# A change to a kernel

A Trainium2 kernel in raw Bass. Each change is traced through the code before it is run; then its result is given, and at the end why.

## The inputs

From the reference program:

~~~python
kernel_name = 'mk_seq_postln_d2_jaxref_r8_99eb1a'
~~~

The reference program's inputs, by name, type and shape:

~~~text
L0_attn_x: float32 [2, 1024, 128]
L0_attn_Wq: float32 [512, 128]
L0_attn_Wk: float32 [512, 128]
L0_attn_Wv: float32 [1024, 128]
L0_attn_Wg: float32 [1024, 128]
L0_attn_Wo: float32 [128, 1024]
L0_attn_gn_weight: float32 [1024]
L0_attn_gn_bias: float32 [1024]
L0_ffn_norm1_w: float32 [128]
L0_ffn_norm2_w: float32 [128]
L0_ffn_Wq: float32 [128, 128]
L0_ffn_Wdkv: float32 [64, 128]
L0_ffn_Wuk: float32 [128, 64]
L0_ffn_Wuv: float32 [128, 64]
L0_ffn_Wo: float32 [128, 128]
L0_ffn_ln_g: float32 [64]
L0_ffn_ln_b: float32 [64]
L0_ffn_gate_w: float32 [4, 128]
L0_ffn_gate_b: float32 [4]
L0_ffn_W1: float32 [4, 512, 128]
L0_ffn_b1: float32 [4, 512]
L0_ffn_W2: float32 [4, 128, 512]
L0_ffn_b2: float32 [4, 128]
L1_attn_Wq: float32 [128, 128]
L1_attn_bq: float32 [128]
L1_attn_Wk: float32 [128, 128]
L1_attn_bk: float32 [128]
L1_attn_Wv: float32 [128, 128]
L1_attn_bv: float32 [128]
L1_attn_Wo: float32 [128, 128]
L1_ffn_weight: float32 [128, 128]
~~~

## The kernel

This version passes the check below. Parts that the changes do not touch are left out, as marked.

~~~python
from contextlib import ExitStack
from itertools import accumulate
import concourse.bass as bass
from concourse import mybir
import numpy as np
F32 = mybir.dt.float32
BF16 = mybir.dt.bfloat16
I32 = mybir.dt.int32
U32 = mybir.dt.uint32
ALU = mybir.AluOpType
ACT = mybir.ActivationFunctionType
AX = mybir.AxisListType
P = 128
B, T = 2, 1024
NT = T // P
NTILE = B * NT
RH, RD, RV = 8, 64, 128
AH, AD = 16, 8
HG = 4
NG = AH // HG
NS = 3
VROWS, VW = 32, AD + 1
KV = 64
NE, HID = 4, 512
EM = HID // P
PARTS = 3
HALF = 64
Q_OF, K_OF = (0, 0, 0, 1, 1, 1, 2), (0, 1, 2, 0, 1, 2, 0)
NPROD = len(Q_OF)
SROWS = NPROD * AD
MROWS = SROWS + PARTS
EROWS = MROWS + 2
# ... lines 33 to 36 left out
C = 512
# ... lines 38 to 42 left out
PROBS = 3
# ... lines 44 to 59 left out
    slots = [2 * (s % 4) + s // 4 for s in range(RH)]
# ... lines 61 to 94 left out
    k_rows, q_rows = np.ones((EROWS - SROWS, 2, T), dtype=f), np.zeros((2, 2, 2, C), dtype=f)
# ... lines 96 to 110 left out
    slots = [2 * (s % 4) + s // 4 for s in range(RH)]
# ... lines 112 to 119 left out
    gn = np.stack([a["L0_attn_gn_weight"], a["L0_attn_gn_bias"]])
# ... lines 121 to 145 left out
        self.tensor, self.words, self.at, self.most = tensor, words, 0, 0
    def tile(self, *shape, dtype=F32, rows=P):
        n = int(np.prod(shape))
        words = n if dtype != BF16 else (n + 1) // 2
        a = self.tensor[0:rows, self.at:self.at + words]
        self.at += words
        self.most = max(self.most, self.at)
        assert self.at <= self.words, (self.at, self.words)
        if dtype != F32:
            a = a.bitcast(dtype)
        if len(shape) == 1:
            return a
        names = " ".join("abcde"[:len(shape)])
        sizes = {k: s for k, s in zip("abcde", shape)}
        return a.rearrange(f"p ({names}) -> p {names}", **sizes)
def build(nc, d, out, phases=5):
    ctx = ExitStack()
    with ctx:
        words = 52000
        A = Arena(ctx.enter_context(nc.sbuf_tensor("arena", [P, words], F32)), words)
        PS = ctx.enter_context(nc.psum_tensor("banks", [P, 8, 512], F32))
        def sem(name):
            return ctx.enter_context(nc.semaphore(name))
        def bank(b):
            return PS[:, b, :]
        def pair(q):
            return PS[:, 2 * q:2 * q + 2, :].rearrange("p b n -> p (b n)")
        q_dram = nc.dram_tensor("q_products", [2, B, P, NPROD, T], BF16, kind="Internal").ap()
        k_dram = nc.dram_tensor("k_products", [2, B, P, NPROD, T], BF16, kind="Internal").ap()
        xs_dram = [nc.dram_tensor(f"sorted_rows_{b}", [SORTED * P, P + 1], F32, kind="Internal").ap() for b in range(B)]
        ys_dram = [nc.dram_tensor(f"expert_rows_{b}", [T + SORTED * P, P], F32, kind="Internal").ap() for b in range(B)]
        X = A.tile(NTILE, P)
        ident = A.tile(P)
        masks = A.tile(12, P, dtype=BF16)
        identb = masks[:, 9, :]
        stats = A.tile(NTILE, 6)
        mv = A.tile(NTILE, 2)
# ... lines 183 to 189 left out
        wqk, wv, wg = A.tile(2 * RH * RD), A.tile(RH * RV), A.tile(RH * RV)
        wo = A.tile(RH, P)
        gn = A.tile(2, RH)
# ... lines 193 to 196 left out
        XT = A.tile(NTILE, P)
# ... lines 198 to 207 left out
        oc = [A.tile(RH, P) for _ in range(2)]
        wmean, gvar, grs, gnt = A.tile(RH), A.tile(RH), A.tile(RH), A.tile(2, RH)
        osq = A.tile(RH, P)
        on = A.tile(RH, P)
        sig = A.tile(RH, P)
        ga = A.tile(RH, P)
        uu = A.tile(RH, P)
# ... lines 215 to 236 left out
        lat, latT = [A.tile(QT, KV) for _ in range(2)], [A.tile(C, rows=KV) for _ in range(2)]
        raw = [[A.tile(C) for _ in range(2)] for _ in range(2)]
        group_end = A.at
        A.at = common_end
# ... lines 241 to 248 stand in the diff
        tsum, tsc, thalf = A.tile(1), A.tile(1), A.tile(1)
        ones = A.tile(P)
        t_xT = A.tile(NTILE, P)
# ... lines 252 to 258 left out
        A.at = table_at
        w1 = [A.tile(HID) for _ in range(W1S)]
        assert A.at <= group_at
        A.at = group_at
        xs, hsT, hid = A.tile(SORTED, P + 1), A.tile(SORTED * P), [A.tile(HID) for _ in range(2)]
        hn = A.tile(NT, P + 1)
        assert A.at <= group_end
        A.at = latent_at
# ... lines 267 to 269 left out
        A.at = pick_at
# ... lines 271 to 285 left out
        qk_done, rot_muls, rot_ready = sem("qk_done"), sem("rot_muls"), sem("rot_ready")
# ... lines 287 to 289 left out
        sc_done, sc_masked = sem("sc_done"), sem("sc_masked")
        delta_done, state_dec, state_ready = sem("delta_done"), sem("state_dec"), sem("state_ready")
        wv_centred, o_done, o_kept = sem("wv_centred"), sem("o_done"), sem("o_kept")
        o_squared, var_summed = sem("o_squared"), sem("var_summed")
        o_rstd, o_normed = sem("o_rstd"), sem("o_normed")
        g_done, g_silu = sem("g_done"), sem("g_silu")
        onT_done, onT_affine, u_ready = sem("onT_done"), sem("onT_affine"), sem("u_ready")
        y_done, y_added = sem("y_done"), sem("y_added")
# ... lines 298 to 305 left out
        use_full, use_emptied = sem("bank7_full"), sem("bank7_emptied")
        part_stored = [[sem(f"{w}_parts_stored_{c}") for c in range(2)] for w in "qk"]
        PART_DMAS = (3, 3)
        pj = {k: sem("p_" + k) for k in ("q_full", "q_part0", "q_rem", "q_part1", "q_part2",
                                         "k_full", "k_part0", "k_rem", "k_part1", "k_part2")}
        counts = {}
        def chain(eng, s):
            def link(ins):
                counts[s.name] = counts.get(s.name, 0) + 1
                ins.then_inc(s, 1)
                eng.wait_ge(s, counts[s.name])
            return link
        def barrier(eng, n):
            eng.drain().then_inc(phase_end, 1)
            eng.wait_ge(phase_end, 4 * n)
# ... lines 321 to 329 left out
        def root_of(eng, link, y, v, tmp):
            link(eng.tensor_tensor(y, v, epst[:, 1:2].to_broadcast(list(v.shape)), ALU.pow))
            link(eng.tensor_tensor(tmp, y, y, ALU.mult))
            link(eng.tensor_tensor(tmp, tmp, v, ALU.mult))
            link(eng.tensor_scalar(tmp, tmp, -0.5, 1.5, ALU.mult, ALU.add))
            return eng.tensor_tensor(y, y, tmp, ALU.mult)
        def heads(a, n=RH):
            return a.rearrange("p (h v) -> p h v", h=n)
        def spread(a, n, w):
            return a.unsqueeze(2).to_broadcast([P, n, w])
        def statistics(v_, link, lo, hi):
# ... lines 341 to 343 left out
            for i in range(lo, hi):
                ins = v_.bn_aggr(mv[:, i, :], stats[:, i, :])
            link(ins)
# ... lines 347 to 352 stand in the diff
        def first_of(m):
            return NT - 1 + QT * m
        USES = {(first_of(m) + i // 2, i % 2): (kind, m) for m in range(2)
                for i, kind in enumerate("T A Q S L K KS V".split())}
# ... lines 357 to 391 left out
        def latents_scaled(m):
            c = m % 2
            for t in range(QT):
# ... lines 395 to 400 stand in the diff
            return e_.tensor_tensor(rem[w][m % 2], kq[w][m % 2], parts[w][m % 2][:, 0, :], ALU.subtract)
        def part1(w, m):
            return nc.scalar.activation(parts[w][m % 2][:, 1, :], rem[w][m % 2], ACT.Copy)
# ... lines 404 to 407 left out
        def _(sp):
            sp.dma_start(ident, d["c_ident"]).then_inc(load["x_first"], 16)
            x_in = d["x"].rearrange("(n p) d -> p n d", p=P)
            sp.dma_start(X[:, 0:4, :], x_in[:, 0:4, :]).then_inc(load["x_first"], 16)
# ... lines 412 to 418 left out
            sp.dma_start(wg, d["r_wg"]).then_inc(load["gv"], 16)
            sp.dma_start(decay, d["c_decay"].rearrange("p s t -> p (s t)")).then_inc(load["rest"], 16)
            sp.dma_start(gchunk, d["c_gchunk"].rearrange("p s t -> p (s t)")).then_inc(load["rest"], 16)
            sp.dma_start(wo, d["r_wo"]).then_inc(load["wo"], 16)
            sp.dma_start(gn, d["r_gn"]).then_inc(load["wo"], 16)
            sp.dma_start(masks.rearrange("p m q -> p (m q)").bitcast(F32), d["c_mask"].rearrange("p m q -> p (m q)")) \
              .then_inc(load["mask"], 16)
            for t, name in ((tab_cos, "c_kcos"), (tab_sin, "c_ksin"), (wq2, "k_wq"), (wdkv, "k_wdkv"),
                            (wuk2, "k_wuk"), (wuv, "k_wuv"), (wout, "k_wo"), (norms, "k_norm"), (lnp, "k_ln"),
                            (token, "c_token")):
# ... lines 429 to 437 stand in the diff
                for k in range(4):
                    i = 4 * q + k
                    ins = nc.tensor.transpose(bank(2 + q)[:, k * P:(k + 1) * P], X[:, i, :], ident)
# ... lines 441 to 465 left out
                    ins = nc.tensor.matmul(bk, wuk2[:, ("K", "KS").index(kind), :], latT[c], start=True, stop=True)
# ... lines 467 to 471 left out
            pe.wait_ge(load["x_first"], 32)
# ... lines 473 to 479 stand in the diff
                    pe.wait_ge(rot_ready, n + 1)
                    ready(pe, y_added, n - 2)
                    ready(pe, state_ready, n)
# ... lines 483 to 499 left out
                if this:
# ... lines 501 to 510 left out
                    for p4 in range(4):
                        for par in range(2):
                            rows = slice(par * RD, (par + 1) * RD)
# ... lines 514 to 517 left out
                if 0 <= i < NTILE:
                    if n == 1:
                        pe.wait_ge(load["gv"], 32)
                    if n + 1 < NTILE:
# ... lines 522 to 531 stand in the diff
                    if last:
                        nc.tensor.matmul(bank(6)[:, 0:P], ident, ident, start=True, stop=True).then_inc(delta_done, 1)
# ... lines 534 to 541 left out
                if this:
                    ready(pe, state_ready, n)
                    if not first:
                        for p4 in range(4):
                            for par in range(2):
                                rows = slice(par * RD, (par + 1) * RD)
                                nc.tensor.matmul(bank(2 + par)[:, p4 * P:(p4 + 1) * P], qkT[rows, p4, :],
                                                 state[(n - 1) % 2][rows, p4 * P:(p4 + 1) * P],
                                                 start=(p4 == 0), stop=False, skip_group_check=True)
                    pe.wait_ge(sc_masked, n + 1)
                    for s in range(RH):
# ... lines 553 to 587 stand in the diff
                    c = (n + 1) % NT
                    qk3 = pair(0).rearrange("p (g e) -> p g e", e=RD // 2)
                    qk4 = pair(0).rearrange("p (h z e) -> p h z e", h=2 * RH, z=2)
# ... lines 591 to 599 left out
                    v_.tensor_tensor(rot[(n + 1) % 2][:, 512:1024], rc[:, 512:1024], rs[:, 512:1024],
                                     ALU.add).then_inc(k_rotated, 1)
                if n == -1:
                    dve.wait_ge(load["gv"], 32)
# ... lines 604 to 626 stand in the diff
                        v_.tensor_copy(state[n % 2], bank(6)).then_inc(state_ready, 1)
                    elif n % NT < NT - 1:
                        dve.wait_ge(state_dec, n + 1)
# ... lines 630 to 642 stand in the diff
                        t = slice(QT * m, QT * (m + 1))
                        link(v_.tensor_scalar(rstd[:, t], mv[:, t, 1], 1e-5, None, ALU.add))
# ... lines 645 to 648 left out
                    if n == at:
                        pos = USE[at, 1]
                        dve.wait_ge(use_emptied, pos + 1)
                        latents_statted(link, m).then_inc(lat_statted, 1)
                        dve.wait_ge(lat_statted, m + 1)
                    if n == at + 1:
# ... lines 655 to 668 stand in the diff
            link = chain(pool, pool_step)
# ... lines 670 to 676 stand in the diff
                    ready(pool, state_ready, n)
                    if n % NT:
# ... lines 679 to 692 stand in the diff
                        pool.wait_ge(lat_statted, m + 1)
                        latents_rooted(link, m).then_inc(lat_rooted, 1)
                if n + 1 < NTILE:
# ... lines 696 to 702 left out
                    g_.tensor_tensor(heads(kd[m % 2]), heads(rot[m % 2][:, 512:1024]), spread(gk, RH, RD),
                                     ALU.mult).then_inc(rot_ready, 1)
                for m in range(2):
                    at = first_of(m)
                    if n == at + 2:
                        if m == 0:
                            pool.wait_ge(load2, 160)
                        pool.wait_ge(use_emptied, USE[at + 1, 1] + 1)
                        rotated(link, 0, m).then_inc(pj["q_full"], 1)
# ... lines 712 to 718 stand in the diff
            link = chain(act, act_step)
            for q in range(4):
                act.wait_ge(xT_done, q + 1)
                s_.activation(XT[:, 4 * q:4 * q + 4, :], bank(2 + q).rearrange("p (k t) -> p k t", k=4),
                              ACT.Copy).then_inc(xT_copied, 1)
            def empty_bank7(n, slot):
# ... lines 725 to 740 left out
                elif kind in ("K", "KS"):
                    parted(act, "k_full", m - 1)
                    ins = s_.activation(raw[1][("K", "KS").index(kind)], bk, ACT.Copy)
                else:
                    ins = s_.activation(V[:, 0, QT * c:QT * (c + 1), :, 0:AD].rearrange("p t h e -> p (t h) e"),
# ... lines 746 to 772 stand in the diff
                    s_.activation(vv[n % 2].rearrange("p s t -> p (s t)"), pair(1), ACT.Copy).then_inc(v_copied, 1)
                empty_bank7(n, 0)
                for m in range(2):
                    at = first_of(m)
                    if n == at + 3:
# ... lines 778 to 800 stand in the diff
        bias_scaled = sem("bias_scaled")
        av_cleared = sem("av_cleared")
# ... lines 803 to 805 left out
        stack = [sem(f"stack_loaded_{k}") for k in range(NS)]
        stack_late = [sem(f"late_queries_loaded_{k}") for k in range(NS)]
        mrow = [sem(f"max_rows_loaded_{k}") for k in range(2)]
        ones_loaded = sem("ones_loaded")
        ring_full, ring_dve, ring_act = sem("ring_full"), sem("ring_used_by_dve"), sem("ring_used_by_act")
        score_done, exp_done, av_done = sem("score_done"), sem("exp_done"), sem("av_done")
        o_copied, mx_ready, m_split = sem("o_copied"), sem("mx_ready"), sem("m_split")
# ... lines 813 to 817 left out
# ... lines 818 to 825 stand in the diff
# ... lines 826 to 836 left out
        def queries(m, kt):
# ... lines 838 to 843 stand in the diff
                return CROSS - 7 + (u - CROSS) // 2
            return max(u - LEADS[1], CROSS - 7 + NT // 2)
        def experts_of(b):
# ... lines 847 to 858 left out
            for c, k in enumerate((one, two)):
                at += [(end + 4 + d + c, (kind, k)) for d, kind in (
                    (0, "scale"), (1, "D"), (2, "q"), (2, "k"), (6, "v"))]
                at += [(end + 4 + d + c, (x + kind, 4 + k)) for d, kind in (
# ... lines 863 to 878 stand in the diff
# ... lines 879 to 926 left out
        def attention():
# ... lines 928 to 930 left out
            def _(sp):
# ... lines 932 to 988 left out
                def fetch_rows(b):
                    sp.wait_ge(ys_put[b], 16 * SORTED)
                    sp.wait_ge(x_summed, 2 * b)
                    rows = ys_dram[b][0:T].rearrange("(t p) o -> p t o", p=P)
# ... lines 993 to 995 left out
                def load_all(n):
                    load_stack(n, 0)
                    load_stack(n, 1)
# ... lines 999 to 1007 left out
# ... lines 1008 to 1017 stand in the diff
# ... lines 1018 to 1046 left out
            def _(pool):
# ... lines 1048 to 1054 stand in the diff
                        parted(pool, "qk"[w] + "_part0", k - 2)
                        rotated(link, w, k).then_inc(pj["qk"[w] + "_full"], 1)
                    elif kind == "ln3":
# ... lines 1058 to 1064 left out
                    elif kind == "split":
# ... lines 1066 to 1076 left out
                        for i in range(PARTS):
                            rows = Qs[n % NS][SROWS + i:SROWS + i + HALF + 1:HALF, c].rearrange("r x (j q) -> r (x j) q", q=P)
# ... lines 1079 to 1123 left out
                        g_.tensor_copy(parts[1][k % 2][:, 0, :], kq[1][k % 2]).then_inc(pj["k_part0"], 1)
                    elif kind == "k_part1":
                        parted(pool, "k_rem", k)
                        g_.tensor_copy(parts[1][k % 2][:, 1, :], rem[1][k % 2]).then_inc(pj["k_part1"], 1)
# ... lines 1128 to 1137 left out
            def _(pe):
# ... lines 1139 to 1141 left out
                for kind, k in order():
                    if kind in RINGED:
                        r = place[kind, k]
# ... lines 1145 to 1151 stand in the diff
                        k_ = n % NS
                        causal = m < BLOCKS
                        if x == 0 and j == 0:
                            if c:
                                pe.wait_ge(stack_late[k_], 16 * LATE_DMAS * (n // NS + 1))
                            else:
                                pe.wait_ge(stack[k_], 16 * STACK_DMAS * (n // NS + 1))
# ... lines 1159 to 1162 left out
                        first = ring_bank(r)
                        qc, qo = qt // QT, qt % QT * P
                        for par in range(2):
                            rows = slice(HALF * par, HALF * par + SROWS)
# ... lines 1167 to 1170 left out
                        for z, (one, two) in enumerate(terms):
                            for par in range(2):
                                rows = slice(HALF * par, HALF * (par + 1))
# ... lines 1174 to 1206 left out
                    elif kind == "M":
                        pe.wait_ge(mx_ready, k + 1)
                        nc.tensor.transpose(bk[0:MAXIMA, 0:P], mx[k % 2][:, 0, :], ident).then_inc(ring_full, 1)
                    elif kind == "S":
                        s, x = k
                        m, kt = us[s]
# ... lines 1213 to 1219 stand in the diff
                        lo, hi = queries(m, kt)
                        o = lo - c * C
                        diag = m < BLOCKS and kt // QT == c
# ... lines 1223 to 1229 stand in the diff
                                ins.then_inc(score_done, 1)
# ... lines 1231 to 1237 stand in the diff
                    elif kind == "V":
# ... lines 1239 to 1242 left out
                        if x == 0:
                            if u == 0:
                                pe.wait_ge(av_cleared, 1)
# ... lines 1246 to 1343 left out
                        nc.tensor.matmul(bk, wqkv[:, "qk".index(kind), :], hT1[k % 2], start=True, stop=True) \
# ... lines 1345 to 1369 left out
            def _(act):
# ... lines 1371 to 1387 stand in the diff
                        s_.activation(twp, tw, ACT.Abs, accum_out=tsum).then_inc(t_abs, 1)
                    elif kind == "V":
                        u, x = k
                        m, kt = us[u]
                        if x == 1 and kt == tiles(m) - 1:
# ... lines 1393 to 1395 left out
                            s_.activation(osb[:, m % 2, :], bank(AV_BANK), ACT.Copy).then_inc(o_copied, 1)
# ... lines 1397 to 1481 left out
                    elif kind in ("L", "R") and k >= B:
                        act.wait_ge(x2_shift if kind == "L" else t_shift, k - B + 1)
                        for i in range(QT * k + QT // 2, QT * (k + 1)):
                            ins = s_.activation(X[:, i, :], X[:, i, :], ACT.Identity, scale=newt[:, 1, i:i + 1],
                                                bias=shift[:, i:i + 1])
                        ins.then_inc(x2_late if kind == "L" else t_late, 1)
                    elif kind == "q_part0":
# ... lines 1489 to 1493 left out
                        part0(0, k).then_inc(pj["q_part0"], 1)
                    elif kind == "q_part1":
                        parted(act, "q_rem", k)
                        part1(0, k).then_inc(pj["q_part1"], 1)
            @block.vector
            def _(dve):
                v_ = nc.vector
                link = chain(dve, dve_step)
# ... lines 1502 to 1515 stand in the diff
                        width = min(C, (qt + 1) * P - kc * C) if m < BLOCKS else C
                        two_banks = PS[:, ring_bank(r):ring_bank(r) + 2, 0:width]
                        of = mx[m % 2][:, kc, :].rearrange("p (r y j) -> p r y j", r=2, j=QT)[:, :, x, qt % QT]
                        v_.tensor_reduce(of, two_banks, AX.X, ALU.max).then_inc(ring_dve, 1)
# ... lines 1520 to 1676 left out
                    elif kind == "L":
# ... lines 1678 to 1685 left out
                        for i in range(lo, lo + QT // 2 if k >= B else hi):
                            ins = v_.tensor_scalar(X[:, i, :], X[:, i, :], mv[:, i, 0:1], newt[:, 1, i:i + 1],
# ... lines 1688 to 1700 stand in the diff
                for q in range(B):
# ... lines 1702 to 1707 left out
            def _(sp):
                rows = out.rearrange("(n p) d -> p n d", p=P)
# ... lines 1710 to 1733 left out
~~~

## The check

Each version is built for the chip and then run in the instruction-level simulator with its race detector on. The run must end, and the outputs must be finite and agree with the reference within bounds. A version can fail by a data race, a semaphore race, a deadlock, NaN or inf, wrong values, a read of memory that it has not written, or a refusal by the build. The simulator fills memory that was never written with NaN and refuses most reads of bytes that still belong to an earlier tile.

## Change 1, to the kernel above

~~~diff
--- before.py
+++ after.py
@@ -241,8 +241,8 @@
         Pr = [A.tile(HG, C) for _ in range(PROBS)]
         assert A.at <= stacks_at
         A.at = stacks_at
-        Qs = [A.tile(2, 2, C, dtype=BF16) for _ in range(NS)]
-        Ks = [A.tile(2, T, dtype=BF16) for _ in range(NS)]
+        slots = [(A.tile(2, 2, C, dtype=BF16), A.tile(2, T, dtype=BF16)) for _ in range(NS)]
+        Qs, Ks = zip(*slots[1:], slots[0])
         assert A.at <= outputs_at
         A.at = outputs_at
         tw, twp, twn = A.tile(P), A.tile(P), A.tile(P)
@@ -347,6 +347,9 @@
         def parted(eng, kind, m):
             if m >= 0:
                 eng.wait_ge(pj[kind], m + 1)
+        def ready(e, s, n):
+            if n >= 1:
+                e.wait_ge(s, n)
         def stored_wait(eng, w, i):
             if i >= 2:
                 eng.wait_ge(part_stored[w][i % 2], 16 * PART_DMAS[w] * (i // 2))
@@ -395,6 +398,69 @@
                 ins = nc.vector.tensor_scalar(lat[c][:, t, :], lat[c][:, t, :], lmv[c][:, t, 0:1], lrs[c][:, t:t + 1],
                                               ALU.subtract, ALU.mult)
             return ins
+        def gate_product(pe, i):
+            for s in range(RH):
+                ins = nc.tensor.matmul(bank(s // 4)[:, (s % 4) * P:(s % 4 + 1) * P],
+                                       wg[:, s * P:(s + 1) * P], XT[:, i, :], start=True, stop=True)
+            ins.then_inc(g_done, 1)
+        def project_out(pe, i):
+            pe.wait_ge(u_ready, i + 1)
+            ready(pe, y_added, i)
+            ready(pe, use_emptied, sum(at <= (i + 2, 1) for at in USES))
+            for s in range(RH):
+                ins = nc.tensor.matmul(bank(7)[:, 0:P], uu[:, s, :], wo[:, s, :],
+                                       start=(s == 0), stop=(s == RH - 1))
+            ins.then_inc(y_done, 1)
+        def turn_normed(pe, i):
+            pe.wait_ge(o_normed, i + 1)
+            pe.wait_ge(sc_masked, min(i + 2, NTILE))
+            for s in range(RH):
+                ins = nc.tensor.transpose(bank(4 + s // 4)[:, (s % 4) * P:(s % 4 + 1) * P], on[:, s, :], ident)
+            ins.then_inc(onT_done, 1)
+        def keep_output(act, i):
+            act.wait_ge(o_done, i + 1)
+            ready(act, o_normed, i - 1)
+            nc.scalar.activation(oc[i % 2].rearrange("p s t -> p (s t)"), pair(1), ACT.Copy).then_inc(o_kept, 1)
+            act.wait_ge(o_kept, i + 1)
+            ready(act, var_summed, i)
+            nc.scalar.activation(osq, oc[i % 2], ACT.Square).then_inc(o_squared, 1)
+        def affine(act, i):
+            act.wait_ge(onT_done, i + 1)
+            ready(act, u_ready, i)
+            for s in range(RH):
+                ins = nc.scalar.activation(ga[:, s, :], bank(4 + s // 4)[:, (s % 4) * P:(s % 4 + 1) * P],
+                                           ACT.Identity, scale=gn[:, 0, s:s + 1], bias=gn[:, 1, s:s + 1])
+            ins.then_inc(onT_affine, 1)
+        def open_gate(act, i):
+            act.wait_ge(g_done, i + 1)
+            ready(act, u_ready, i)
+            nc.scalar.activation(sig.rearrange("p s t -> p (s t)"), pair(0), ACT.Silu).then_inc(g_silu, 1)
+        def sum_squares(dve, i):
+            dve.wait_ge(o_squared, i + 1)
+            ready(dve, o_rstd, i)
+            nc.vector.tensor_reduce(gvar, osq, AX.X, ALU.add).then_inc(var_summed, 1)
+        def gated(dve, i):
+            dve.wait_ge(onT_affine, i + 1)
+            dve.wait_ge(g_silu, i + 1)
+            ready(dve, y_done, i)
+            nc.vector.tensor_tensor(uu, ga, sig, ALU.mult).then_inc(u_ready, 1)
+        def normalise(dve, i):
+            dve.wait_ge(o_rstd, i + 1)
+            ready(dve, onT_done, i)
+            nc.vector.tensor_tensor(on, oc[i % 2], spread(grs, RH, P), ALU.mult).then_inc(o_normed, 1)
+        def add_output(dve, link, i):
+            v_ = nc.vector
+            dve.wait_ge(y_done, i + 1)
+            v_.tensor_tensor(X[:, i, :], bank(7)[:, 0:P], X[:, i, :], ALU.add).then_inc(y_added, 1)
+            dve.wait_ge(y_added, i + 1)
+            link(v_.bn_stats(stats[:, i, :], X[:, i, :]))
+            link(v_.bn_aggr(mv[:, i, :], stats[:, i, :]))
+        def group_root(pool, link, i):
+            g_ = nc.gpsimd
+            pool.wait_ge(var_summed, i + 1)
+            link(g_.tensor_scalar(gvar, gvar, 1.0 / RV, 1e-5, ALU.mult, ALU.add))
+            ready(pool, o_normed, i)
+            root_of(g_, link, grs, gvar, gnt[:, 0, :]).then_inc(o_rstd, 1)
         def part0(w, m):
             return nc.scalar.activation(parts[w][m % 2][:, 0, :], kq[w][m % 2], ACT.Copy)
         def remainder(e_, w, m):
@@ -429,9 +495,6 @@
                 sp.dma_start(t, d[name]).then_inc(load2, 16)
             for b in range(B):
                 sp.dma_start(xs_dram[b], d["c_pads"]).then_inc(xs_cleared, 16)
-        def ready(e, s, n):
-            if n >= 1:
-                e.wait_ge(s, n)
         @block.tensor
         def _(pe):
             def turn_x(q):
@@ -473,7 +536,7 @@
             turn_x(0)
             pe.wait_ge(load["qk"], 80)
             pe.wait_ge(xT_copied, 1)
-            for n in range(-1, NTILE + 2):
+            for n in range(-1, NTILE):
                 this = 0 <= n < NTILE
                 first, last = n % NT == 0, n % NT == NT - 1
                 if this:
@@ -522,10 +585,7 @@
                         pe.wait_ge(rot_muls, n + 2)
                     else:
                         pe.wait_ge(g_silu, i)
-                    for s in range(RH):
-                        ins = nc.tensor.matmul(bank(s // 4)[:, (s % 4) * P:(s % 4 + 1) * P],
-                                               wg[:, s * P:(s + 1) * P], XT[:, i, :], start=True, stop=True)
-                    ins.then_inc(g_done, 1)
+                    gate_product(pe, i)
                 use_bank7(n, 1)
                 if this:
                     pe.wait_ge(v_copied, n + 1)
@@ -553,35 +613,19 @@
                         ins = nc.tensor.matmul(bank(2 + s // 4)[:, (s % 4) * P:(s % 4 + 1) * P], sm[:, s, :],
                                                vv[n % 2][:, s, :], start=first, stop=True, skip_group_check=not first)
                     ins.then_inc(o_done, 1)
-                i = n - 2
-                if 0 <= i < NTILE:
-                    pe.wait_ge(u_ready, i + 1)
-                    ready(pe, y_added, i)
-                    ready(pe, use_emptied, sum(at <= (n, 1) for at in USES))
-                    for s in range(RH):
-                        ins = nc.tensor.matmul(bank(7)[:, 0:P], uu[:, s, :], wo[:, s, :],
-                                               start=(s == 0), stop=(s == RH - 1))
-                    ins.then_inc(y_done, 1)
-                i = n - 1
-                if 0 <= i < NTILE:
-                    pe.wait_ge(o_normed, i + 1)
-                    pe.wait_ge(sc_masked, min(n + 1, NTILE))
-                    for s in range(RH):
-                        ins = nc.tensor.transpose(bank(4 + s // 4)[:, (s % 4) * P:(s % 4 + 1) * P], on[:, s, :], ident)
-                    ins.then_inc(onT_done, 1)
-            barrier(pe, 1)
+                if n >= 2:
+                    project_out(pe, n - 2)
+                if n >= 1:
+                    turn_normed(pe, n - 1)
         @block.vector
         def _(dve):
             v_ = nc.vector
             link = chain(dve, dve_step)
             dve.wait_ge(load["qk"], 80)
-            for n in range(-1, NTILE + 2):
+            for n in range(-1, NTILE):
                 this = 0 <= n < NTILE
-                i = n - 1
-                if 0 <= i < NTILE:
-                    dve.wait_ge(o_squared, i + 1)
-                    ready(dve, o_rstd, i)
-                    v_.tensor_reduce(gvar, osq, AX.X, ALU.add).then_inc(var_summed, 1)
+                if n >= 1:
+                    sum_squares(dve, n - 1)
                 if n + 1 < NTILE:
                     dve.wait_ge(qk_done, n + 2)
                     ready(dve, rot_ready, n + 1)
@@ -604,23 +648,20 @@
                     link(v_.tensor_reduce(wmean, heads(wv), AX.X, ALU.add))
                     link(v_.tensor_scalar(wmean, wmean, 1.0 / RV, None, ALU.mult))
                     v_.tensor_tensor(heads(wv), heads(wv), spread(wmean, RH, P), ALU.subtract).then_inc(wv_centred, 1)
-                i = n - 2
-                if 0 <= i < NTILE:
-                    dve.wait_ge(onT_affine, i + 1)
-                    dve.wait_ge(g_silu, i + 1)
-                    ready(dve, y_done, i)
-                    v_.tensor_tensor(uu, ga, sig, ALU.mult).then_inc(u_ready, 1)
+                if n >= 2:
+                    gated(dve, n - 2)
                 if this:
                     if n == 0:
                         dve.wait_ge(load["rest"], 32)
                     dve.wait_ge(sc_done, n + 1)
                     ready(dve, o_done, n)
                     v_.tensor_tensor(sm.rearrange("p s t -> p (s t)"), pair(2), decay, ALU.mult).then_inc(sc_masked, 1)
-                i = n - 1
-                if 0 <= i < NTILE:
-                    dve.wait_ge(o_rstd, i + 1)
-                    ready(dve, onT_done, i)
-                    v_.tensor_tensor(on, oc[i % 2], spread(grs, RH, P), ALU.mult).then_inc(o_normed, 1)
+                if n >= 1:
+                    normalise(dve, n - 1)
+                for m in range(2):
+                    if n == first_of(m) + 4:
+                        parted(dve, "k_part0", m)
+                        remainder(v_, 1, m).then_inc(pj["k_rem"], 1)
                 if this:
                     dve.wait_ge(delta_done, n + 1)
                     if n % NT == 0:
@@ -630,13 +671,8 @@
                         v_.tensor_tensor(state[n % 2], stdec, bank(6), ALU.add).then_inc(state_ready, 1)
                     else:
                         v_.memset(epst[:, 0:1], 0.0).then_inc(state_ready, 1)
-                i = n - 2
-                if 0 <= i < NTILE:
-                    dve.wait_ge(y_done, i + 1)
-                    v_.tensor_tensor(X[:, i, :], bank(7)[:, 0:P], X[:, i, :], ALU.add).then_inc(y_added, 1)
-                    dve.wait_ge(y_added, i + 1)
-                    link(v_.bn_stats(stats[:, i, :], X[:, i, :]))
-                    link(v_.bn_aggr(mv[:, i, :], stats[:, i, :]))
+                if n >= 2:
+                    add_output(dve, link, n - 2)
                 for m in range(3):
                     at = first_of(m)
                     if n == at - 2:
@@ -655,14 +691,12 @@
                         dve.wait_ge(lat_rooted, m + 1)
                         latents_scaled(m).then_inc(lat_ready, 1)
                     if n == at + 3:
-                        for w, x in enumerate("qk"):
-                            parted(dve, x + "_part0", m)
-                            remainder(v_, w, m).then_inc(pj[x + "_rem"], 1)
+                        parted(dve, "q_part0", m)
+                        remainder(v_, 0, m).then_inc(pj["q_rem"], 1)
                     if n == at + 4:
                         for w, x in enumerate("qk"):
                             parted(dve, x + "_part1", m)
                             part2(v_, w, m).then_inc(pj[x + "_part2"], 1)
-            barrier(dve, 1)
         @block.gpsimd
         def _(pool):
             g_ = nc.gpsimd
@@ -670,7 +704,7 @@
             link(g_.memset(epst[:, 1:2], -0.5))
             link(g_.memset(V[:, :, :, :, AD:VW].rearrange("p b t h e -> p (b t h) e"), 1.0))
             pool.wait_ge(load["qk"], 80)
-            for n in range(-1, NTILE + 1):
+            for n in range(-1, NTILE):
                 if 0 <= n < NTILE:
                     if n == 0:
                         pool.wait_ge(load["rest"], 32)
@@ -679,14 +713,10 @@
                         g_.tensor_tensor(stdec, state[(n - 1) % 2], gchunk, ALU.mult).then_inc(state_dec, 1)
                     else:
                         g_.memset(stdec[:, 0:1], 0.0).then_inc(state_dec, 1)
-                i = n - 1
-                if 0 <= i < NTILE:
-                    pool.wait_ge(var_summed, i + 1)
-                    link(g_.tensor_scalar(gvar, gvar, 1.0 / RV, 1e-5, ALU.mult, ALU.add))
-                    ready(pool, o_normed, i)
-                    root_of(g_, link, grs, gvar, gnt[:, 0, :]).then_inc(o_rstd, 1)
+                if n >= 1:
+                    group_root(pool, link, n - 1)
                 for m in range(3):
-                    if n == first_of(m) - 1:
+                    if n == first_of(m) - (m < 2):
                         pool.wait_ge(n1_scaled, m + 1)
                         norm1_rooted(link, m).then_inc(n1_rooted, 1)
                     if m < 2 and n == first_of(m) + 1:
@@ -712,7 +742,6 @@
                     if n == at + 3:
                         pool.wait_ge(use_emptied, USE[at + 3, 0] + 1)
                         rotated(link, 1, m).then_inc(pj["k_full"], 1)
-            barrier(pool, 1)
         @block.scalar
         def _(act):
             s_ = nc.scalar
@@ -746,27 +775,15 @@
                                         bk.rearrange("p (x e) -> p x e", e=AD), ACT.Copy)
                 ins.then_inc(use_emptied, 1)
             act.wait_ge(load["wo"], 32)
-            for n in range(NTILE + 2):
-                i = n - 1
-                if 0 <= i < NTILE:
-                    act.wait_ge(o_done, i + 1)
-                    ready(act, o_normed, i - 1)
-                    s_.activation(oc[i % 2].rearrange("p s t -> p (s t)"), pair(1), ACT.Copy).then_inc(o_kept, 1)
-                    act.wait_ge(o_kept, i + 1)
-                    ready(act, var_summed, i)
-                    s_.activation(osq, oc[i % 2], ACT.Square).then_inc(o_squared, 1)
+            for n in range(NTILE):
+                if n >= 1:
+                    keep_output(act, n - 1)
                 if n < NTILE:
                     act.wait_ge(qkT_done, n + 1)
                     ready(act, o_done, n)
                     s_.activation(qkT.rearrange("p s t -> p (s t)"), pair(3), ACT.Copy).then_inc(qkT_copied, 1)
-                i = n - 2
-                if 0 <= i < NTILE:
-                    act.wait_ge(onT_done, i + 1)
-                    ready(act, u_ready, i)
-                    for s in range(RH):
-                        ins = s_.activation(ga[:, s, :], bank(4 + s // 4)[:, (s % 4) * P:(s % 4 + 1) * P],
-                                            ACT.Identity, scale=gn[:, 0, s:s + 1], bias=gn[:, 1, s:s + 1])
-                    ins.then_inc(onT_affine, 1)
+                if n >= 2:
+                    affine(act, n - 2)
                 if n < NTILE:
                     act.wait_ge(v_done, n + 1)
                     ready(act, o_done, n - 1)
@@ -778,23 +795,20 @@
                         parted(act, "q_full", m)
                         part0(0, m).then_inc(pj["q_part0"], 1)
                     if n == at + 4:
-                        for w, x in enumerate("qk"):
-                            parted(act, x + "_rem", m)
-                            part1(w, m).then_inc(pj[x + "_part1"], 1)
-                i = n - 1
-                if 0 <= i < NTILE:
-                    act.wait_ge(g_done, i + 1)
-                    ready(act, u_ready, i)
-                    s_.activation(sig.rearrange("p s t -> p (s t)"), pair(0), ACT.Silu).then_inc(g_silu, 1)
+                        parted(act, "k_full", m)
+                        part0(1, m).then_inc(pj["k_part0"], 1)
+                        parted(act, "q_rem", m)
+                        part1(0, m).then_inc(pj["q_part1"], 1)
+                if n >= 1:
+                    open_gate(act, n - 1)
                 empty_bank7(n, 1)
-                for m in range(3):
+                for m in range(2):
                     if n == first_of(m) - 1:
                         act.wait_ge(n1_rooted, m + 1)
                         norm1_made(m).then_inc(n1_made, 1)
-                    if m < 2 and n == first_of(m) + 3:
-                        parted(act, "k_full", m)
-                        part0(1, m).then_inc(pj["k_part0"], 1)
-            barrier(act, 1)
+                    if n == first_of(m) + 4:
+                        parted(act, "k_rem", m)
+                        part1(1, m).then_inc(pj["k_part1"], 1)
         load_gate, load_picks = sem("load_gate"), sem("load_picks")
         load_w1s = [sem(f"load_w1_{z}") for z in range(W1S)]
         load4, load5 = sem("load_biased"), sem("load_ternary")
@@ -818,8 +832,8 @@
         x_summed, x_statted, x_rooted, x1_ready = (sem("x_" + k) for k in ("summed", "statted", "rooted", "scaled"))
         BLOCKS = 2 * B * NG
         MS = 2 * BLOCKS
-        RING = (4, 6)
-        SCORES, AV_BANK = 3, 3
+        RING = (2, 0)
+        S_BANK, SCORES, AV_BANK = 4, 3, 7
         STACK_DMAS, LATE_DMAS = 4, 2
         LOAD_AT = {7: (0, 3), 10: (1, 4), 11: (9, 12)}
         LEADS = (12, 12)
@@ -838,6 +852,10 @@
             c = m % 2
             return (c * C if m >= BLOCKS else max(kt * P, c * C)), (c + 1) * C
         def scanned(u):
+            if u < LEADS[0] - 5:
+                return u - LEADS[0] + 5
+            if u < LEADS[0] + 5:
+                return (u - LEADS[0] + 5) // 2
             if u < CROSS:
                 return u - LEADS[0]
             if u < CROSS + NT:
@@ -863,16 +881,15 @@
                     (2, "_part0"), (3, "_rem"), (4, "_part1"), (5, "_part2")) for x in "qk"]
             return [(z + d, e) for d, e in at]
         def batch1_projections():
-            first = -LEADS[0]
-            at = [(first, ("T0", 2)), (first, ("ln3", 3)), (first + 1, ("Q", 2)), (first + 1, ("lat", 2)),
-                  (first + 1, ("ls", 2)), (first + 2, ("q_rot", 2)), (first + 4, ("xs3", 3)), (first + 4, ("hn", 3)),
-                  (first + 5, ("T0", 3)), (first + 6, ("ln", 2)), (first + 7, ("Q", 3)), (first + 7, ("lat", 3)),
-                  (first + 7, ("KL", 2)), (first + 8, ("K", 2)), (first + 8, ("V0", 2)), (first + 8, ("ls", 3)),
-                  (first + 9, ("q_rot", 3)), (first + 9, ("k_rot", 2)), (first + 12, ("ln", 3)), (first + 13, ("KL", 3)),
-                  (first + 14, ("K", 3)), (first + 15, ("V0", 3)), (first + 15, ("k_rot", 3))]
+            at = [(-8, e) for e in (("D16a", 15), ("D16b", 15), ("hn", 2), ("T0", 2), ("D16c", 15), ("Q", 2), ("lat", 2),
+                                    ("ls", 2), ("q_rot", 2))]
+            at += [(-6, ("D17a", 15)), (-5, ("D17b", 15)), (-2, ("ln3", 3)),
+                   (0, ("ln", 2)), (1, ("KL", 2)), (1, ("xs3", 3)), (2, ("K", 2)), (2, ("hn", 3)), (3, ("V0", 2)),
+                   (3, ("k_rot", 2)), (4, ("T0", 3)), (5, ("Q", 3)), (6, ("lat", 3)), (6, ("q_rot", 3)), (7, ("ls", 3)),
+                   (10, ("ln", 3)), (11, ("KL", 3)), (12, ("K", 3)), (13, ("V0", 3)), (13, ("k_rot", 3))]
             for m in (2, 3):
-                at += [(m + 2 * d, ("q" + kind, m)) for d, kind in enumerate(("_part0", "_rem", "_part1", "_part2"))]
-                at += [(3 * m - 2 + d, ("k" + kind, m)) for d, kind in enumerate(("_part0", "_rem", "_part1", "_part2"))]
+                at += [(4 * m - 4 + 2 * d, ("q" + kind, m)) for d, kind in enumerate(("_part0", "_rem", "_part1", "_part2"))]
+                at += [(10 * m - 15 + d, ("k" + kind, m)) for d, kind in enumerate(("_part0", "_rem", "_part1", "_part2"))]
             return at
         def order():
             after, scans = {}, {}
@@ -1008,10 +1025,14 @@
                 sp.wait_ge(k_rotated, NTILE)
                 sp.wait_ge(rot_ready, NTILE)
                 sp.wait_ge(qkT_done, NTILE)
+                load_all(0)
+                load_ones(sp, 0)
+                load_all(1)
+                load_ones(sp, 1)
                 sp.wait_ge(g_done, NTILE)
-                load_ones(sp)
-                for n in range(NG):
-                    load_all(n)
+                load_all(2)
+                load_ones(sp, 2)
+                load_all(3)
                 store_parts(0, 1)
                 load_all(4)
                 taken(sp, "V0", 3)
@@ -1048,7 +1069,9 @@
                 g_ = nc.gpsimd
                 link = chain(pool, pool_step)
                 for kind, k in order():
-                    if kind in ("q_rot", "k_rot"):
+                    if kind == "D16a":
+                        group_root(pool, link, k)
+                    elif kind in ("q_rot", "k_rot"):
                         w = "qk".index(kind[0])
                         taken(pool, "QK"[w], k)
                         parted(pool, "qk"[w] + "_rem", k - 2)
@@ -1145,7 +1168,20 @@
                         bk = bank(ring_bank(r))
                         if r >= len(RING):
                             emptied(pe, r - len(RING))
-                    if kind == "A":
+                        elif r:
+                            pe.wait_ge(g_silu, NTILE)
+                        else:
+                            pe.wait_ge(o_kept, NTILE)
+                    if kind == "D16a":
+                        pe.wait_ge(g_silu, k)
+                        gate_product(pe, k)
+                    elif kind == "D16b":
+                        project_out(pe, k - 1)
+                    elif kind == "D16c":
+                        turn_normed(pe, k)
+                    elif kind == "D17a":
+                        project_out(pe, k)
+                    elif kind == "A":
                         u, x = k
                         m, j = us[u]
                         n, c = divmod(m, 2)
@@ -1213,7 +1249,9 @@
                         n, c = divmod(m, 2)
                         if x == 0 and kt == 0:
                             if s == 0:
-                                pe.wait_ge(ones_loaded, 16 * NS * 4)
+                                pe.wait_ge(onT_affine, NTILE)
+                            if n < NS:
+                                pe.wait_ge(ones_loaded, 16 * 4 * (n + 1))
                             pe.wait_ge(mrow[m % 2], PARTS * 16 * (m // 2 + 1))
                         q = HG * s + 2 * x
                         ready(pe, exp_done, q + 2 - SCORES)
@@ -1223,7 +1261,7 @@
                         bottom = MROWS if m < BLOCKS else EROWS
                         for par in range(2):
                             rows = slice(HALF * par, HALF * par + bottom)
-                            ins = nc.tensor.matmul(bank((q + par) % SCORES)[:, o:C],
+                            ins = nc.tensor.matmul(bank(S_BANK + (q + par) % SCORES)[:, o:C],
                                                    Ks[n % NS][rows, x, kt * P:(kt + 1) * P],
                                                    Qs[n % NS][rows, c, x, o:C], start=True, stop=not diag)
                             if not diag:
@@ -1231,7 +1269,7 @@
                         for z in range(2 * diag):
                             for par in range(2):
                                 rows = slice(HALF * par, HALF * (par + 1))
-                                ins = nc.tensor.matmul(bank((q + par) % SCORES)[:, o:o + P], masks[rows, 2 + z, :],
+                                ins = nc.tensor.matmul(bank(S_BANK + (q + par) % SCORES)[:, o:o + P], masks[rows, 2 + z, :],
                                                        masks[rows, z, :], start=False, stop=z == 1)
                                 if z == 1:
                                     ins.then_inc(score_done, 1)
@@ -1371,17 +1409,29 @@
                 link = chain(act, act_step)
                 s_ = nc.scalar
                 for kind, k in order():
-                    if kind == "S":
+                    if kind == "D16a":
+                        keep_output(act, k)
+                    elif kind == "D16b":
+                        affine(act, k - 1)
+                        open_gate(act, k)
+                    elif kind == "D17a":
+                        affine(act, k)
+                    elif kind == "S":
                         s, x = k
                         m, kt = us[s]
                         lo, hi = queries(m, kt)
                         o = lo - m % 2 * C
+                        if (s, x) == (0, 0):
+                            act.wait_ge(y_done, NTILE)
+                            act.wait_ge(sc_masked, NTILE)
+                            act.wait_ge(rot_ready, NTILE)
+                            act.wait_ge(state_dec, NTILE)
                         if x == 0:
                             ready(act, av_done, s - PROBS + 1)
                         for h in range(2 * x, 2 * x + 2):
                             q = HG * s + h
                             act.wait_ge(score_done, q + 1)
-                            s_.activation(Pr[s % PROBS][:, h, o:C], bank(q % SCORES)[:, o:C], ACT.Exp) \
+                            s_.activation(Pr[s % PROBS][:, h, o:C], bank(S_BANK + q % SCORES)[:, o:C], ACT.Exp) \
                               .then_inc(exp_done, 1)
                     elif kind == "W":
                         act.wait_ge(load5, 16)
@@ -1502,14 +1552,25 @@
                 def shifted(lo, hi):
                     return v_.scalar_tensor_tensor(out=shift[:, lo:hi], in0=mv[:, lo:hi, 0], scalar=-1.0,
                                                    in1=newt[:, 1, lo:hi], op0=ALU.mult, op1=ALU.mult)
-                v_.memset(bank(AV_BANK), 0.0).then_inc(av_cleared, 1)
                 steer = [None] * B
                 for kind, k in order():
                     if kind in RINGED and kind not in BY_ACT:
                         r = place[kind, k]
                         bk = bank(ring_bank(r))
                         dve.wait_ge(ring_full, r + 1)
-                    if kind == "A":
+                    if kind == "D16a":
+                        sum_squares(dve, k)
+                    elif kind == "D16b":
+                        gated(dve, k - 1)
+                    elif kind == "D16c":
+                        normalise(dve, k)
+                        add_output(dve, link, k - 1)
+                    elif kind == "D17a":
+                        gated(dve, k)
+                    elif kind == "D17b":
+                        add_output(dve, link, k)
+                        v_.memset(bank(AV_BANK), 0.0).then_inc(av_cleared, 1)
+                    elif kind == "A":
                         u, x = k
                         m, j = us[u]
                         qt, kc = maxima_of(m, j)
@@ -1688,13 +1749,12 @@
                                                    ALU.subtract, ALU.mult)
                         ins.then_inc(x2_ready, 1)
                         dve.wait_ge(x2_ready, k + 1)
-        def load_ones(sp):
-            for k in range(NS):
-                for r in range(2):
-                    k_rows = Ks[k][HALF * r + SROWS:HALF * r + EROWS].rearrange("p x t -> p (x t)").bitcast(F32)
-                    q_rows = Qs[k][HALF * r + MROWS:HALF * r + EROWS].rearrange("p c x t -> p (c x t)").bitcast(F32)
-                    sp.dma_start(k_rows, d["c_krows"]).then_inc(ones_loaded, 16)
-                    sp.dma_start(q_rows, d["c_qrows"]).then_inc(ones_loaded, 16)
+        def load_ones(sp, k):
+            for r in range(2):
+                k_rows = Ks[k][HALF * r + SROWS:HALF * r + EROWS].rearrange("p x t -> p (x t)").bitcast(F32)
+                q_rows = Qs[k][HALF * r + MROWS:HALF * r + EROWS].rearrange("p c x t -> p (c x t)").bitcast(F32)
+                sp.dma_start(k_rows, d["c_krows"]).then_inc(ones_loaded, 16)
+                sp.dma_start(q_rows, d["c_qrows"]).then_inc(ones_loaded, 16)
         def finish():
             @block.gpsimd
             def _(pool):
~~~

### Trace

1. Hunks in order.
- Arena: `slots` pairs a Q and a K tile; `zip(*slots[1:], slots[0])` renames them.
- `ready` moves up. Helpers from `gate_product` to `group_root` are factored out.
- PE, DVE, pool and act loops now end at n=15, and `barrier(…, 1)` goes on all four.
- `k_rem`, `k_part0` and `k_part1` of the first phase move to `first_of(m) + 4`. The pool's root for m=2 moves to n=15, and act's `norm1_made` keeps only m<2.
- `RING` becomes (2, 0), the scores use banks 4 to 6, and AV uses bank 7.
- `scanned` and `batch1_projections` get new times, with events D16a to D17b and `hn` 2.
- SP: `load_all(0)`, `load_ones(sp, 0)`, `load_all(1)`, `load_ones(sp, 1)`, wait `g_done`, then slot 2.
- PE gets first-ring waits, an `onT_affine` wait, and `ones_loaded` at `16 * 4 * (n + 1)`.
- Act gets four waits before the first Pr write. The DVE memset of the AV bank moves to D17b. `load_ones` takes a slot.

2. Arena. `slots[1:]` holds two tuples, and with `slots[0]` zip receives three pairs. Qs = (Q1, Q2, Q0) and Ks = (K1, K2, K0). One pair is 1024 + 1024 words and three are 6144 words, the same total as before. The unpack into two names is legal.

3. Retention tail, tile 14. At PE n=15, `project_out(13)` and `turn_normed(14)` run. D16b then does `affine(14)` (onT_done 15), `gated(14)` (onT_affine 15, g_silu 15, y_done 14), and `project_out(14)` (u_ready 15, y_added 14 from DVE's `add_output(13)` at n=15). The USES sum over `at <= (16, 1)` is 16, and 16 bank-7 uses are emptied by n=14. Nothing is owed by a later event.

4. Tile 15. D16a: PE waits g_silu 15, given by act's `open_gate(14)` at n=15, and issues `gate_product(15)`. Act `keep_output(15)` waits o_done 16. DVE `sum_squares(15)` waits o_squared 16. Pool `group_root(15)` waits var_summed 16 and o_normed 15. D16b: act `open_gate(15)` waits u_ready 15, coming from DVE's `gated(14)` in the same event, whose needs are met before it. D16c: `normalise(15)` needs o_rstd 16 and `turn_normed(15)` needs o_normed 16 and sc_masked min(17, 16) = 16. `add_output(14)` needs y_done 15, which PE issued in D16b. D17a and D17b give u_ready 16, y_done 16 and y_added 16. The chain has no cycle.

5. Does `turn_normed(15)` overwrite banks 4 and 5 while act reads tile 14 there? PE earlier waited u_ready 15 in `project_out(14)`, and `gated(14)` waits onT_affine 15. That order holds.

6. Norm of m=2. Act's `norm1_made(2)` is gone from the loop. The new event `("hn", 2)` parallels the existing `("hn", 3)`; its handler is left out. Its input, n1_rooted 3, comes from the pool at n=15, where `15 - (2 < 2)` = 15, after n1_scaled at DVE n=13. A pool at n=15 runs this before D16a, so T0 2 can follow.

7. Ring. Event -8 precedes the first scan: u=0 gives -7, u=6 gives -1, u=7 gives 0, u=16 gives 4 and u=17 gives 5, so the order rises. T0 2 takes r=0, bank pair 2-3, after o_kept 16, when act has read o. Q 2 takes r=1, pair 0-1, after g_silu 16, when Silu has read the gate. Both earlier readers are closed.

8. Score banks. Banks 4 and 5 are last read by `affine(15)`, and PE waits onT_affine 16. Bank 6 at n=15 gets PE's identity product, which DVE does not read (its last branch is a memset of `epst`). Bank 7: the DVE memset follows `add_output(15)`, whose waits on y_done 16 and y_added 16 cover both the PE write and its own read, and PE waits av_cleared before AV.

9. Pr. Act waits y_done, sc_masked, rot_ready and state_dec at 16. y_done 16 is PE's last retention matmul, so readers of uu, wo, sm and kd are done. `sig` and `ga` are read by `gated(15)`, which that y_done follows. The exact aliases are in left-out lines.

10. Stacks. Slots 0 and 1 load after k_rotated, rot_ready and qkT_done at 16 but before g_done; slot 2, at the lowest address, waits g_done. Whether the v matmul's operands lie clear of the two upper slots depends on left-out allocations, so nothing is concluded. Likewise any later barrier with a number above 1 would be left out.

11. ones_loaded. Previously all twelve DMAs counted into one semaphore and PE waited the total, `16 * NS * 4` = 192. Now PE at n=0 waits 64, at n=1 128 and at n=2 192. SP issues four DMAs for slot 0 (64) and then, after `load_all(1)`, four for slot 1 (64 more). Is there a wait that holds slot 1's DMAs until slot 0's have landed? The printed SP lines between them are only `load_all(1)`, whose body is partly left out; no printed SP line waits on `ones_loaded`. The next wait, on g_done, concerns PE and comes after both.

12. Can 64 be reached otherwise? Each DMA adds its 16 as the engines finish separately. The Trainium skill, on why a DMA counts to 16, says that completion is not FIFO for one issuing engine and that two in-flight DMAs on one semaphore can fill each other's count. Example: slot 0 at 60, with one DMA's late engines open, plus 4 from slot 1 gives 64. PE then reads rows SROWS to MROWS of Ks[0] unlanded. The same holds at 128 between slots 1 and 2.

13. Could another wait at S(0) cover slot 0's ones? `stack[k_]` at A counts only the stack DMAs. `mrow[0]` counts the three max-row DMAs. Later issue on the same queue does not prove completion of the ones, and the kernel elsewhere gives each slot its own semaphore (`stack_loaded_{k}`, `max_rows_loaded_{k}`). Step 12 stays open.

14. First-phase k parts. At n=at+4, act issues k_part0 after k_full from the pool at at+3; DVE `k_rem` follows, act `k_part1` comes after `open_gate`, and DVE `part2` closes. For m=1 this is n=15, inside the loop. The batch 1 parts, q at 4, 6, 8, 10 and k at 5 to 8 for m=2, follow their rotations at -8 and 3.

15. Weighing: the tail, ring and bank handover close on printed waits. The partial waits on the shared `ones_loaded` are the one printed fault: 64 and 128 can be met by a later slot's increments. The expected report is a semaphore race at that wait, ahead of any wrong value. What could spare it is an ordering wait in left-out SP lines.

Verdict before the run: it fails with a semaphore race (chance of passing: 35 in 100).

### Result

The version failed with a semaphore race.

~~~text
SemaphoreRace: PE (I-4289) waits for semaphore $198 ones_loaded >= 64, which can be met by SP (I-2951) (incremented it to 16), SP (I-2952) (incremented it to 32), SP (I-2953) (incremented it to 48), SP (I-2954) (incremented it to 64) and also by SP (I-2961) (incremented it to 80), SP (I-2962) (incremented it to 96), SP (I-2963) (incremented it to 112), SP (I-2964) (incremented it to 128): on hardware the wait may pass after either.
~~~

## Trying a fix

Step 12 found this. The 16 to 64 increments are slot 0's, and 80 to 128 are slot 1's, all on `ones_loaded`. A wait inside `load_ones` must hold each later slot until the earlier total lands; it covers 64 and 128 without adding a semaphore.

~~~diff
--- before.py
+++ after.py
@@ -1751,4 +1751,6 @@
                         dve.wait_ge(x2_ready, k + 1)
         def load_ones(sp, k):
+            if k:
+                sp.wait_ge(ones_loaded, 16 * 4 * k)
             for r in range(2):
                 k_rows = Ks[k][HALF * r + SROWS:HALF * r + EROWS].rearrange("p x t -> p (x t)").bitcast(F32)
~~~

SP waits for 64 before slot 1 and for 128 before slot 2, so every increment that a PE wait leaves out follows those it counts. Earlier DMAs complete without PE's help, so the new waits close no cycle. The total stays 192. What remains is a second fault that the first one hid, most likely in the early stack loads over left-out allocations, in the `hn` handler, or in the reused score buffers. Chance of passing: 66 in 100.

The patched version passed the check.

The run confirms that holding each later slot behind 64 or 128 ends the race; the patched version was not run on a chip. The patch cures the fault but adds more order than the data needs: SP stalls before slot 1's and slot 2's ones DMAs, and so do the loads behind them, such as `load_all(3)`. A semaphore for each slot would have needed no such order. The second fault that the forecast allowed for did not appear.

## Why change 1 failed

For a wait for at least a count of DMA increments, an increment that it does not count is safe only when it is ordered after the wait or after the increments that the wait counted. The Trainium skill's DMA page gives the rule behind it: completion is not FIFO per issuing engine, and two in-flight DMAs on one semaphore can fill each other's count.

Before the change PE waited for `16 * NS * 4`, the total of all twelve DMAs, which only all of them together can reach. On a chip PE could read rows of `Ks[0]` that have not landed, so a chip could be harmed too (not run).

The trace in hindsight. The forecast was right, by the real cause. Steps 11 and 12 decided it, and step 13 rightly found no other covering wait at the first S event.

False: step 1, "`k_rem`, `k_part0` and `k_part1` of the first phase move to `first_of(m) + 4`". `k_part1` already ran at `n == at + 4`; it only moved later within that trip. Also false: step 13, where `max_rows_loaded_{k}` is given as a semaphore per slot. There are two of them, picked by `m % 2`, for three slots; `stack_loaded_{k}` and `late_queries_loaded_{k}` are per slot. The verdict does not rest on it.

The message settles the doubt at 64. The one at 128 is not named in it, and the patch mends both, so no run tested that one alone. Steps 6, 9 and 10 leaned on left-out handlers and allocations; the simulator pass of the patched version raised nothing there.

To carry over. When one wait for the total of several DMAs is split into waits for partial counts, check that every later DMA on that semaphore is ordered after the partial wait, or after the counted ones have landed; otherwise hold each group behind the earlier total, or give each group its own semaphore.
